# A change to a kernel

A Trainium2 kernel in Tile for eight cores. Each change is traced through the code before it is run; then its result is given, and at the end why.

## The inputs

From the reference program:

~~~python
kernel_name = 'mk_recurrent_d1_jaxref_r4_32292f'
~~~

The reference program's inputs, by name, type and shape, before any split over the cores:

~~~text
L0_attn_x: bfloat16 [1, 4096, 256]
L0_attn_ln_gamma: bfloat16 [256]
L0_attn_ln_beta: bfloat16 [256]
L0_attn_W_up: bfloat16 [256, 256]
L0_attn_b_up: bfloat16 [256]
L0_attn_conv_w: bfloat16 [128, 1, 3]
L0_attn_conv_b: bfloat16 [128]
L0_attn_W_delta: bfloat16 [128, 128]
L0_attn_b_delta: bfloat16 [128]
L0_attn_W_B: bfloat16 [128, 64]
L0_attn_W_C: bfloat16 [128, 64]
L0_attn_A_log: bfloat16 [128, 64]
L0_attn_D: bfloat16 [128]
L0_attn_W_down: bfloat16 [128, 256]
L0_attn_b_down: bfloat16 [256]
L0_ffn_gate: bfloat16 [256, 8]
L0_ffn_experts_w1: bfloat16 [8, 256, 1024]
L0_ffn_experts_w2: bfloat16 [8, 1024, 256]
L0_ffn_experts_w3: bfloat16 [8, 256, 1024]
~~~

## The kernel

This version passes the check below.

~~~python
import numpy as np
import ml_dtypes
from contextlib import ExitStack
from concourse import mybir, bass
F = mybir.dt.float32
B = mybir.dt.bfloat16
U32 = mybir.dt.uint32
A = mybir.ActivationFunctionType
O = mybir.AluOpType
ET = mybir.EngineType
G = [list(range(8))]
CAP = 160
NE = 8
BF = ml_dtypes.bfloat16
EPS = 1e-5
def input_shard_spec():
    return {"L0_attn_A_log": (("core_a", "core_b", "hbm"), None)}
def _consts():
    ident = np.eye(128)
    tri = (np.arange(128)[:, None] < np.arange(128)[None, :]).astype(np.float64)
    ones = np.ones((128, 128))
    sely = np.zeros((128, 8, 16))
    selb = np.zeros((64, 8, 128))
    for j in range(8):
        for dd in range(2):
            sely[dd * 64:(dd + 1) * 64, j, 2 * j + dd] = 1
            for q in range(4):
                selb[q * 16 + 2 * j + dd, j, dd * 64:(dd + 1) * 64] = 1
    iota = np.broadcast_to(np.arange(CAP), (128, CAP))
    c = np.concatenate([ident, tri, ones, sely.reshape(128, -1), iota], axis=1)
    return c.astype(BF), selb.reshape(64, -1).astype(BF)
def kernel(tc, ins, outs):
    nc = tc.nc
    x = ins["L0_attn_x"]
    cb_np, selb_np = _consts()
    cb_d = nc.inline_tensor(cb_np, name="cbf")
    selb_d = nc.inline_tensor(selb_np, name="selbd")
    slot = np.stack([np.arange(128), 128 + np.arange(128) % 32], axis=1)
    fconst = np.concatenate(
        [np.eye(128), np.broadcast_to(np.arange(8), (128, 8)), slot], axis=1
    ).astype(np.float32)
    cf_d = nc.inline_tensor(fconst, name="cf32")
    mask_np = np.ones((8, 128), np.float32)
    mask_np[0] = 0
    mask_d = nc.inline_tensor(mask_np, name="hmask")
    with ExitStack() as st:
        cp = st.enter_context(tc.sbuf_pool(name="cp", bufs=1))
        wp = st.enter_context(tc.sbuf_pool(name="wp", bufs=3))
        xp = st.enter_context(tc.sbuf_pool(name="xp", bufs=1))
        fst = ExitStack()
        st1 = ExitStack()
        tp = fst.enter_context(tc.sbuf_pool(name="tp", bufs=1))
        ps = st.enter_context(tc.psum_pool(name="ps", bufs=1))
        dp = st.enter_context(tc.tile_pool(name="dr", bufs=1, space=bass.MemoryType.DRAM))
        st.enter_context(tc.manual_schedule(engines={ET.Activation, ET.SP, ET.Pool, ET.DVE, ET.PE}))
        nc.scalar.preload_act_table_set("natural_log_exp_and_others")
        def bank2(name):
            return ps.tile([128, 2, 512], F, name=name, tag="Gp", bufs=3)
        pid = nc.sync.partition_id()
        xt = cp.tile([128, 6, 256], B, name="xt")
        nc.vector.memset(xt[:, 1, :], 0.0)
        nc.vector.memset(xt[:, 5, :], 0.0)
        xr = x[0].rearrange("(p r q) h -> r q p h", p=4, r=8, q=128)
        xq = x[0].rearrange("(t q) h -> t q h", q=128)
        xh = x[0, 7 * 128:31 * 128].rearrange("(p r q) h -> r p q h", p=3, r=8, q=128)
        nc.sync.dma_start(out=xt[:, 0, :], in_=xr[bass.ds(pid, 1), :, 0, :].rearrange("o q h -> (o q) h"))
        nc.sync.dma_start(out=xt[0:2, 1, :], in_=xq[bass.ds((pid + 31) % 32, 1), 126:128, :].rearrange("o q h -> (o q) h"))
        nc.sync.dma_start(out=xt[:, 2:5, :], in_=xr[bass.ds(pid, 1), :, 1:4, :].rearrange("o q p h -> (o q) p h"))
        for p in range(3):
            nc.sync.dma_start(out=xt[2 * p:2 * p + 2, 5, :], in_=xh[bass.ds(pid, 1), p, 126:128, :].rearrange("o q h -> (o q) h"))
        hm = cp.tile([128, 1], F, name="hm")
        nc.sync.dma_start(out=hm[:], in_=mask_d[bass.ds(pid, 1), :].rearrange("o q -> q o"))
        wup = tp.tile([128, 2, 256], B, name="wup")
        nc.scalar.dma_start(out=wup[:], in_=ins["L0_attn_W_up"].rearrange("(k p) d -> p k d", p=128))
        gam = cp.tile([128, 2], B, name="gam")
        bet = cp.tile([128, 2], B, name="bet")
        bup = cp.tile([128, 2], B, name="bup")
        nc.scalar.dma_start(out=gam[:], in_=ins["L0_attn_ln_gamma"].rearrange("(k p) -> p k", p=128))
        nc.scalar.dma_start(out=bet[:], in_=ins["L0_attn_ln_beta"].rearrange("(k p) -> p k", p=128))
        nc.scalar.dma_start(out=bup[:], in_=ins["L0_attn_b_up"].rearrange("(k p) -> p k", p=128))
        cf = cp.tile([128, 138], F, name="cf")
        nc.gpsimd.dma_start(out=cf[:], in_=cf_d[:, :])
        identf = cf[:, 0:128]
        iota8 = cf[:, 128:136]
        slotid = cf[:, 136:138]
        vec = cp.tile([128, 6], B, name="vec")
        nc.scalar.dma_start(out=vec[:, 0:3], in_=ins["L0_attn_conv_w"].rearrange("d o k -> d (o k)"))
        for i, nm in enumerate(("L0_attn_conv_b", "L0_attn_b_delta", "L0_attn_D")):
            (nc.gpsimd if i else nc.scalar).dma_start(out=vec[:, 3 + i:4 + i], in_=ins[nm].rearrange("(p o) -> p o", o=1))
        wdl = cp.tile([128, 128], B, name="wdl")
        nc.gpsimd.dma_start(out=wdl[:], in_=ins["L0_attn_W_delta"][:, :])
        wb2 = cp.tile([128, 2, 64], B, name="wb2")
        wc2 = cp.tile([128, 2, 64], B, name="wc2")
        nc.gpsimd.dma_start(out=wb2[:, 0, :], in_=ins["L0_attn_W_B"][:, :])
        nc.gpsimd.dma_start(out=wc2[:, 0, :], in_=ins["L0_attn_W_C"][:, :])
        selbt = cp.tile([64, 8, 128], B, name="selbt")
        nc.sync.dma_start(out=selbt[:], in_=selb_d[:, :].rearrange("p (j c) -> p j c", j=8))
        cb = cp.tile([128, 3 * 128 + 128 + CAP], B, name="cb")
        nc.sync.dma_start(out=cb[:], in_=cb_d[:, :])
        ident = cb[:, 0:128]
        tri = cb[:, 128:256]
        ones = cb[:, 256:384]
        sely = cb[:, 384:512].rearrange("p (j c) -> p j c", j=8)
        iota = cb[:, 512:512 + CAP]
        gtb = cp.tile([128, 2, 8], B, name="gtb")
        nc.sync.dma_start(out=gtb[:], in_=ins["L0_ffn_gate"].rearrange("(k p) e -> p k e", p=128))
        alog = tp.tile([8, 128], B, name="alog")
        nc.sync.dma_start(out=alog[:], in_=ins["L0_attn_A_log"].rearrange("(j dd) n -> j (dd n)", dd=2))
        w1t, w3t, w2t = {}, {}, {}
        def load_13(e):
            w1t[e] = wp.tile([128, 2, 1024], B, name="w1", tag="w1")
            w3t[e] = wp.tile([128, 2, 1024], B, name="w3", tag="w3")
            nc.sync.dma_start(out=w1t[e][:], in_=ins["L0_ffn_experts_w1"][e].rearrange("(k p) i -> p k i", p=128))
            nc.sync.dma_start(out=w3t[e][:], in_=ins["L0_ffn_experts_w3"][e].rearrange("(k p) i -> p k i", p=128))
        def load_2(e):
            w2t[e] = wp.tile([128, 8, 256], B, name="w2", tag="w2")
            nc.sync.dma_start(out=w2t[e][:], in_=ins["L0_ffn_experts_w2"][e].rearrange("(c p) h -> p c h", p=128))
        def load_w(e):
            if e < NE:
                load_13(e)
                load_2(e)
        eps = cp.tile([128, 2], F, name="eps")
        nc.vector.memset(eps[:, 0:1], EPS)
        nc.vector.memset(eps[:, 1:2], EPS * EPS)
        for h in (wb2, wc2):
            nc.gpsimd.tensor_copy(out=h[:, 1, :], in_=h[:, 0, :])
        st6 = cp.tile([128, 6, 6], F, name="st6")
        mv = cp.tile([128, 6, 2], F, name="mv")
        lnw = cp.tile([128, 6], F, name="lnw")
        rs12 = cp.tile([128, 6], F, name="rs12")
        nb12 = cp.tile([128, 6], F, name="nb12")
        yn = tp.tile([128, 6, 256], F, name="yn")
        def ln(s0, s1):
            for t in range(s0, s1):
                nc.vector.bn_stats(out=st6[:, t, :], in_=xt[:, t, :])
            for t in range(s0, s1):
                nc.vector.bn_aggr(out=mv[:, t, :], in_=st6[:, t, :])
        def ln_act(s0, s1):
            sl = slice(s0, s1)
            nc.scalar.activation(out=lnw[:, sl], in_=mv[:, sl, 1], func=A.Ln, bias=eps[:, 1:2], scale=1.0 + EPS)
            nc.scalar.activation(out=rs12[:, sl], in_=lnw[:, sl], func=A.Exp, scale=-0.5)
        def ln_norm(s0, s1, eng):
            sl = slice(s0, s1)
            nc.vector.scalar_tensor_tensor(out=nb12[:, sl], in0=mv[:, sl, 0], scalar=-1.0, in1=rs12[:, sl], op0=O.mult, op1=O.mult)
            for t in range(s0, s1):
                eng.tensor_scalar(out=yn[:, t, :], in0=xt[:, t, :], scalar1=rs12[:, t:t + 1], scalar2=nb12[:, t:t + 1], op0=O.mult, op1=O.add)
        ln(0, 2)
        ln_act(0, 2)
        gamf = cp.tile([128, 2], F, name="gamf")
        nc.vector.tensor_copy(out=gamf[:], in_=gam[:])
        wupg = cp.tile([128, 2, 256], B, name="wupg")
        for k in range(2):
            nc.vector.tensor_scalar(out=wupg[:, k, :], in0=wup[:, k, :], scalar1=gamf[:, k:k + 1], scalar2=None, op0=O.mult)
        ln_norm(0, 2, nc.vector)
        pm = ps.tile([128, 2], F, name="pm", tag="M")
        for c in range(2):
            for k in range(2):
                nc.tensor.matmul(pm[:, c:c + 1], lhsT=wup[:, k, c * 128:(c + 1) * 128], rhs=bet[:, k:k + 1], start=k == 0, stop=k == 1)
        bias_up = cp.tile([128, 2], F, name="bias_up")
        nc.vector.tensor_tensor(out=bias_up[:], in0=pm[:], in1=bup[:], op=O.add)
        vf = cp.tile([128, 6], F, name="vf")
        nc.vector.tensor_copy(out=vf[:], in_=vec[:])
        yn32 = tp.tile([128, 2, 4, 128], F, name="yn32")
        ub = cp.tile([128, 4, 128], B, name="ub")
        yb, dlt, dud, dlt_c, dud_c = {}, [], [], {}, {}
        B2 = [cp.tile([128, 8, 128], B, name=f"B2_{p}") for p in range(4)]
        C2 = [cp.tile([128, 8, 128], B, name=f"C2_{p}") for p in range(4)]
        fr = {}
        ylo = tp.tile([128, 2, 4, 128], B, name="ylo")
        def front_up(g, p0, n, slots, hs):
            y2 = bank2("yT")
            yT = [y2[:, k, 0:130 * n].rearrange("p (a b) -> p a b", a=n) for k in range(2)]
            for k in range(2):
                nc.tensor.transpose(yT[k][:, :, 0:2], yn[0:2 * n, hs, k * 128:(k + 1) * 128], identf[0:2 * n, 0:2 * n])
                for i, s in enumerate(slots):
                    nc.tensor.transpose(yT[k][:, i, 2:130], yn[:, s, k * 128:(k + 1) * 128], identf)
            ynb = cp.tile([128, 2, n, 130], B, name=f"ynb{g}")
            yb[g] = ynb
            nc.vector.tensor_copy(out=ynb[:, 0], in_=yT[0])
            nc.scalar.activation(out=ynb[:, 1], in_=yT[1], func=A.Copy)
            for k in range(2):
                nc.scalar.activation(out=yn32[:, k, p0:p0 + n], in_=yT[k][:, :, 2:130], func=A.Copy)
        def front_lo(g, p0, n):
            nc.gpsimd.tensor_tensor(out=ylo[:, :, p0:p0 + n], in0=yn32[:, :, p0:p0 + n], in1=yb[g][:, :, :, 2:130], op=O.subtract)
        def front_conv(g, p0, n):
            ynb = yb[g]
            lp = bank2("lp")[:, 0, 0:130 * n].rearrange("p (a b) -> p a b", a=n)
            for k in range(2):
                nc.tensor.matmul(lp, lhsT=wupg[:, k, 0:128], rhs=ynb[:, k], start=k == 0, stop=k == 1)
            fr[g, 3] = lp
        def front_conv2(g, p0, n):
            lp = fr[g, 3]
            lf = tp.tile([128, n, 130], F, name=f"lf{g}")
            c1 = tp.tile([128, n, 128], F, name=f"c1{g}")
            fr[g, 4] = (lf, c1)
            if g == 1:
                nc.scalar.activation(out=lf[:], in_=lp, func=A.Identity, bias=bias_up[:, 0:1])
                nc.scalar.activation(out=c1[:], in_=lf[:, :, 2:130], func=A.Identity, scale=vf[:, 2:3], bias=vf[:, 3:4])
        def front_conv3(g, p0, n):
            lp = fr[g, 3]
            lf, c1 = fr[g, 4]
            if g == 0:
                nc.vector.tensor_scalar(out=lf[:], in0=lp, scalar1=bias_up[:, 0:1], scalar2=None, op0=O.add)
                nc.vector.tensor_scalar(out=lf[:, 0, 0:2], in0=lf[:, 0, 0:2], scalar1=hm[:], scalar2=None, op0=O.mult)
                nc.vector.tensor_scalar(out=c1[:], in0=lf[:, :, 2:130], scalar1=vf[:, 2:3], scalar2=vf[:, 3:4], op0=O.mult, op1=O.add)
            nc.vector.scalar_tensor_tensor(out=c1[:], in0=lf[:, :, 1:129], scalar=vf[:, 1:2], in1=c1[:], op0=O.mult, op1=O.add)
            nc.vector.scalar_tensor_tensor(out=c1[:], in0=lf[:, :, 0:128], scalar=vf[:, 0:1], in1=c1[:], op0=O.mult, op1=O.add)
            eu = tp.tile([128, n, 128], F, name=f"eu{g}")
            nc.vector.tensor_scalar(out=eu[:], in0=c1[:], scalar1=-80.0, scalar2=None, op0=O.max)
            nc.scalar.activation(out=eu[:], in_=eu[:], func=A.Exp, scale=-1.0)
            nc.scalar.activation(out=eu[:], in_=eu[:], func=A.Ln, bias=1.0)
            nc.scalar.activation(out=eu[:], in_=eu[:], func=A.Exp, scale=-1.0)
            fr[g, 0] = (c1, eu)
        def front_u(g, p0, n):
            c1, eu = fr[g, 0]
            u = ub[:, p0:p0 + n, :]
            nc.vector.tensor_tensor(out=u, in0=c1[:], in1=eu[:], op=O.mult)
        def front_delta(g, p0, n):
            u = ub[:, p0:p0 + n, :]
            z2 = bank2("zb")
            z3 = bank2("zc")
            zd, bps = (z2[:, k, 0:128 * n].rearrange("p (a b) -> p a b", a=n) for k in range(2))
            cps = z3[:, 0, 0:128 * n].rearrange("p (a b) -> p a b", a=n)
            nc.tensor.matmul(zd, lhsT=wdl[:], rhs=u, start=True, stop=True)
            nc.tensor.matmul(bps, lhsT=wb2[:].rearrange("p a b -> p (a b)"), rhs=u, start=True, stop=True)
            nc.tensor.matmul(cps, lhsT=wc2[:].rearrange("p a b -> p (a b)"), rhs=u, start=True, stop=True)
            fr[g, 2] = (zd, bps, cps)
        def front_delta2(g, p0, n):
            u = ub[:, p0:p0 + n, :]
            zd, bps, cps = fr[g, 2]
            az = tp.tile([128, n, 128], F, name=f"az{g}")
            nc.scalar.activation(out=az[:], in_=zd, func=A.Abs, bias=vf[:, 4:5])
            nc.scalar.activation(out=az[:], in_=az[:], func=A.Exp, scale=-1.0)
            nc.scalar.activation(out=az[:], in_=az[:], func=A.Ln, bias=1.0)
            dlf = tp.tile([128, n, 128], F, name=f"dlf{g}")
            b2l = tp.tile([128, n, 128], B, name=f"b2l{g}")
            if g == 1:
                nc.scalar.activation(out=dlf[:], in_=zd, func=A.Relu, bias=vf[:, 4:5])
                nc.scalar.activation(out=b2l[:], in_=bps, func=A.Copy)
            else:
                nc.vector.tensor_scalar(out=dlf[:], in0=zd, scalar1=vf[:, 4:5], scalar2=0.0, op0=O.add, op1=O.max)
                nc.vector.tensor_copy(out=b2l[:], in_=bps)
            c2l = tp.tile([128, n, 128], B, name=f"c2l{g}")
            nc.scalar.activation(out=c2l[:], in_=cps, func=A.Copy)
            nc.vector.tensor_tensor(out=dlf[:], in0=dlf[:], in1=az[:], op=O.add)
            dul = tp.tile([128, n, 128], B, name=f"dul{g}")
            nc.vector.tensor_tensor(out=dul[:], in0=dlf[:], in1=u, op=O.mult)
            hl = tp.tile([128, 2, n, 128], B, name=f"hl{g}")
            nc.vector.tensor_copy(out=hl[:, 0], in_=dlf[:])
            nc.vector.tensor_tensor(out=hl[:, 1], in0=dlf[:], in1=hl[:, 0], op=O.subtract)
            fr[g, 1] = (b2l, c2l, dul, hl)
        exd = {}
        dus = tp.tile([16, 1, 8, 128], B, name="dus")
        for g, (p0, n) in enumerate(((0, 1), (1, 3))):
            exd[g] = (cp.tile([64, n, 8, 128], B, name=f"dlt{g}"), dp.tile([16, n, 8, 128], B, name=f"dud{g}"))
            for i in range(n):
                dlt_c[p0 + i] = (exd[g][0], i)
                dud_c[p0 + i] = (exd[g][1], i)
        def ex_outs(g, p0, n):
            return ([dus[:]] if g == 0 else []) + [exd[g][0][:], exd[g][1][:]] + [B2[p][:] for p in range(p0, p0 + n)] + [C2[p][:] for p in range(p0, p0 + n)]
        def ex_send(cc, g, p0, n):
            dl_t, du_t = exd[g]
            b2l, c2l, dul, hl = fr[g, 1]
            pat = "R (S a) q c -> S a q R c"
            S = cc.sems
            i1 = 0
            ib, ic = [], []
            def bc(i):
                ib.append(cc.remote_dma_broadcast_einops(B2[p0 + i][:], b2l[:, i], remote_sem=S[2 + 2 * i], repeat="R p c -> S p R c"))
                ic.append(cc.remote_dma_broadcast_einops(C2[p0 + i][:], c2l[:, i], remote_sem=S[3 + 2 * i], repeat="R p c -> S p R c"))
            if g == 0:
                bc(0)
            for q in range(4):
                i1 += cc.remote_dma_broadcast_einops(dl_t[16 * q:16 * q + 16], hl[:, q % 2], remote_sem=S[1], rearrange=pat)
            if g == 0:
                i2 = cc.remote_dma_broadcast_einops(dus[:], dul[:], remote_sem=S[4], rearrange=pat)
            i0 = cc.remote_dma_broadcast_einops(du_t[:], dul[:], remote_sem=S[0], rearrange=pat)
            if g == 1:
                for i in range(n):
                    bc(i)
            cc.wait_inc(S[0], i0, acquire=[du_t[:]])
            cc.wait_inc(S[1], i1, acquire=[dl_t[:]])
            if g == 0:
                cc.wait_inc(S[4], i2, acquire=[dus[:]])
            for i in range(n):
                cc.wait_inc(S[2 + 2 * i], ib[i], acquire=[B2[p0 + i][:]])
                cc.wait_inc(S[3 + 2 * i], ic[i], acquire=[C2[p0 + i][:]])
        with tc.collective(replica_groups=G, shared_outs=ex_outs(0, 0, 1), sems=5) as cc:
            front_up(0, 0, 1, [0], 1)
            ln(2, 4)
            front_conv(0, 0, 1)
            front_conv2(0, 0, 1)
            front_conv3(0, 0, 1)
            ln(4, 6)
            ln_act(2, 6)
            front_u(0, 0, 1)
            ln_norm(2, 6, nc.gpsimd)
            front_delta(0, 0, 1)
            front_delta2(0, 0, 1)
            ex_send(cc, 0, 0, 1)
        pa = ps.tile([128, 8], B, name="pa", tag="M")
        nc.tensor.transpose(pa[:, 0:8], alog[:], ident[0:8, 0:8])
        aneg = cp.tile([128, 8], F, name="aneg")
        nc.scalar.activation(out=aneg[:], in_=pa[:], func=A.Exp)
        nc.vector.tensor_scalar(out=aneg[:], in0=aneg[:], scalar1=-1.0, scalar2=None, op0=O.mult)
        last = cp.tile([128, 8], F, name="last")
        dub, dAs, ypsd, bs = {}, {}, {}, {}
        def load_du(p, q):
            du_t, i = dud_c[p]
            t = xp.tile([128, 2, 1024], B, name="dub", tag="dub", bufs=4)
            dub[p, q] = t
            for dd in range(2):
                src = du_t[:].rearrange("(j dd) q r c -> dd q j (r c)", dd=2)[dd:dd + 1, i, 2 * q:2 * q + 2, :]
                nc.sync.dma_start(out=t[64 * dd:64 * dd + 64], in_=src.broadcast_to((64, 2, 1024)))
        def ex(s):
            p, j = divmod(s, 8)
            dl_t, i = dlt_c[p]
            dA = xp.tile([128, 1024], F, name="dA", tag="dA", bufs=7)
            dAs[s] = dA
            dl = bank2("dl")
            for hh in range(2):
                nc.tensor.matmul(dl[:, hh, :], lhsT=selbt[32 * hh:32 * hh + 32, j, :], rhs=dl_t[32 * hh:32 * hh + 32, i, 4 * hh:4 * hh + 4, :],
                                 start=True, stop=True, tile_position=(32 * hh, 0))
            nc.scalar.activation(out=dA[:], in_=dl[:].rearrange("p a b -> p (a b)"), func=A.Exp, scale=aneg[:, j:j + 1])
        def bstep(s):
            p, j = divmod(s, 8)
            b = xp.tile([128, 1024], B, name="b", tag="b", bufs=4)
            bs[s] = b
            if s < 1:
                t = bank2("dup")
                for hh in range(2):
                    nc.tensor.matmul(t[:, hh, :], lhsT=selbt[0:16, j, :], rhs=dus[:, 0, 4 * hh:4 * hh + 4, :], start=True, stop=True)
                nc.vector.tensor_tensor(out=b[:], in0=B2[p][:].rearrange("p a b -> p (a b)"), in1=t[:].rearrange("p a b -> p (a b)"), op=O.mult)
                return
            nc.gpsimd.tensor_tensor(out=b[:], in0=B2[p][:].rearrange("p a b -> p (a b)"), in1=dub[p, j // 2][:, j % 2, :], op=O.mult)
        hs, chs = {}, {}
        PCH = (4, 5, 6, 8, 10, 11, 12, 14, 16, 17, 18, 20, 22, 23, 25, 27)
        def hstep(s):
            p, j = divmod(s, 8)
            h = xp.tile([128, 1024], B, name="h", tag="h", bufs=3)
            hs[s] = h
            nc.vector.tensor_tensor_scan(out=h[:], data0=dAs[s][:], data1=bs[s][:], initial=0.0 if p == 0 else last[:, j:j + 1], op0=O.mult, op1=O.add)
        def chstep(s):
            p, j = divmod(s, 8)
            h = hs[s]
            if p < 3:
                nc.vector.tensor_copy(out=last[:, j:j + 1], in_=h[:, 1023:1024])
            ch = xp.tile([128, 1024], B, name="ch", tag="ch", bufs=3)
            chs[s] = ch
            eng = nc.gpsimd if s in PCH else nc.vector
            eng.tensor_tensor(out=ch[:], in0=C2[p][:].rearrange("p a b -> p (a b)"), in1=h[:], op=O.mult)
        def ystep(s):
            p, j = divmod(s, 8)
            if j == 0:
                ypsd[p] = ps.tile([128, 512], F, name="yps", tag="M" if p % 2 else "Y", bufs=1)
            for hh in range(2):
                nc.tensor.matmul(ypsd[p][32 * hh:32 * hh + 16, :], lhsT=sely[:, j, :], rhs=chs[s][:, hh * 512:(hh + 1) * 512],
                                 start=j == 0, stop=j == 7, tile_position=(0, 32 * hh))
        nex, nb, nl = [0], [0], [0]
        ysb, yT_in = {}, {}
        def yevac(p):
            y = xp.tile([16, 8, 128], B, name="ysb", tag="ysb", bufs=1)
            for hh in range(2):
                if p == 3 and hh == 1:
                    nc.vector.tensor_copy(out=y[:, 4:8, :], in_=ypsd[p][32:48, :].rearrange("p (a b) -> p a b", a=4))
                    continue
                nc.scalar.activation(out=y[:, 4 * hh:4 * hh + 4, :], in_=ypsd[p][32 * hh:32 * hh + 16, :].rearrange("p (a b) -> p a b", a=4), func=A.Copy)
            ysb[p] = y
        def LD(k=1):
            for _ in range(k):
                if nl[0] < 16:
                    load_du(nl[0] // 4, nl[0] % 4)
                    nl[0] += 1
        def E(k=1):
            for _ in range(k):
                if nex[0] < 32:
                    ex(nex[0])
                    nex[0] += 1
        def bpre(k):
            while nb[0] < min(32, k):
                bstep(nb[0])
                nb[0] += 1
        def slot(s, nE=0, units=(), pe=(), mid=(), b=3):
            if s % 2 == 1 and s > 2:
                LD()
            bpre(s + b)
            if s < 32:
                hstep(s)
            for u in units:
                unit_mm(*u)
            E(nE)
            if 11 <= s < 28 and s % 8 == 3:
                yevac(s // 8 - 1)
            if 0 <= s - 3 < 32:
                ystep(s - 3)
            for f in pe:
                f()
            if 0 <= s - 1 < 32:
                chstep(s - 1)
            if 11 <= s < 28 and s % 8 == 3:
                send_y(s // 8 - 1)
            for u in units:
                unit_hid(*u)
            for f in mid:
                f()
        def send_y(p):
            yr = cp.tile([128, 128], B, name=f"yr{p}")
            with tc.collective(replica_groups=G, shared_outs=[yr[:]], sems=1) as cc:
                i = cc.remote_dma_broadcast_einops(yr[:], ysb[p][:], remote_sem=cc.sems[0], rearrange="R a S c -> S (R a) c")
                cc.wait_inc(cc.sems[0], i, acquire=[yr[:]])
            yT_in[p] = yr
        load_w(0)
        LD(4)
        load_w(1)
        load_w(2)
        TS = [0, 2, 3, 4]
        cc1 = st1.enter_context(tc.collective(replica_groups=G, shared_outs=ex_outs(1, 1, 3), sems=8))
        front_up(1, 1, 3, [2, 3, 4], 5)
        front_lo(0, 0, 1)
        front_lo(1, 1, 3)
        E(1)
        bpre(1)
        front_conv(1, 1, 3)
        front_conv2(1, 1, 3)
        E(1)
        slot(0, 0, mid=(lambda: front_conv3(1, 1, 3), lambda: bpre(2)), b=1)
        lg = ps.tile([128, 4, 8], F, name="lg", tag="M")
        for p in range(4):
            for k in range(2):
                hi = yb[0][:, k, 0, 2:130] if p == 0 else yb[1][:, k, p - 1, 2:130]
                nc.tensor.matmul(lg[:, p, :], lhsT=hi, rhs=gtb[:, k, :], start=k == 0, stop=False)
                nc.tensor.matmul(lg[:, p, :], lhsT=ylo[:, k, p, :], rhs=gtb[:, k, :], start=False, stop=k == 1)
        lnv = cp.tile([128, 6], F, name="lnv")
        rstd1 = cp.tile([128, 6], F, name="rstd1")
        std2 = cp.tile([128, 6], F, name="std2")
        nc.scalar.activation(out=lnv[:], in_=mv[:, :, 1], func=A.Ln, bias=eps[:, 0:1])
        nc.scalar.activation(out=rstd1[:], in_=lnv[:], func=A.Exp, scale=-0.5)
        nc.scalar.activation(out=std2[:], in_=lnw[:], func=A.Exp, scale=0.5)
        nb1 = cp.tile([128, 6], F, name="nb1")
        nc.vector.scalar_tensor_tensor(out=nb1[:], in0=mv[:, :, 0], scalar=-1.0, in1=rstd1[:], op0=O.mult, op1=O.mult)
        xnb = cp.tile([128, 4, 256], B, name="xnb")
        for p in range(4):
            s = TS[p]
            nc.gpsimd.tensor_scalar(out=xnb[:, p, :], in0=xt[:, s, :], scalar1=rstd1[:, s:s + 1], scalar2=nb1[:, s:s + 1], op0=O.mult, op1=O.add)
        E(1)
        slot(1, 0, b=2)
        front_u(1, 1, 3)
        front_delta(1, 1, 3)
        nc.vector.tensor_tensor(out=std2[:], in0=std2[:], in1=rstd1[:], op=O.mult)
        L = lg
        m8 = cp.tile([128, 4, 8], F, name="m8")
        ix = cp.tile([128, 4, 8], U32, name="ix")
        for p in range(4):
            nc.vector.max(out=m8[:, p, :], in_=L[:, p, :])
            nc.vector.max_index(out=ix[:, p, :], in_max=m8[:, p, :], in_values=L[:, p, :])
        ixf = cp.tile([128, 4, 2], F, name="ixf")
        nc.vector.tensor_copy(out=ixf[:], in_=ix[:, :, 0:2])
        oh = [cp.tile([128, 4, 8], F, name=f"oh{i}") for i in range(2)]
        i8b = iota8.unsqueeze(1).broadcast_to((128, 4, 8))
        for i in range(2):
            nc.vector.tensor_tensor(out=oh[i][:], in0=i8b, in1=ixf[:, :, i:i + 1].broadcast_to((128, 4, 8)), op=O.is_equal)
        sel = cp.tile([128, 4, 8], B, name="sel")
        nc.vector.tensor_tensor(out=sel[:], in0=oh[0][:], in1=oh[1][:], op=O.add)
        dm = cp.tile([128, 4], F, name="dm")
        nc.vector.tensor_tensor(out=dm[:], in0=m8[:, :, 1], in1=m8[:, :, 0], op=O.subtract)
        nc.vector.tensor_tensor(out=dm[:, 0:1], in0=dm[:, 0:1], in1=std2[:, 0:1], op=O.mult)
        nc.vector.tensor_tensor(out=dm[:, 1:4], in0=dm[:, 1:4], in1=std2[:, 2:5], op=O.mult)
        w12 = cp.tile([128, 2, 4], F, name="w12")
        e2 = cp.tile([128, 4], F, name="e2")
        nc.scalar.activation(out=e2[:], in_=dm[:], func=A.Exp)
        pp = ps.tile([128, 4, 8], F, name="pp", tag="M")
        for p in range(4):
            for p2 in range(p + 1):
                nc.tensor.matmul(pp[:, p, :], lhsT=tri if p2 == p else ones, rhs=sel[:, p2, :], start=p2 == 0, stop=p2 == p)
        slot(2, 0, b=3)
        front_delta2(1, 1, 3)
        E(1)
        bpre(7)
        ex_send(cc1, 1, 1, 3)
        st1.close()
        nc.vector.tensor_scalar(out=w12[:, 0, :], in0=e2[:], scalar1=1.0, scalar2=None, op0=O.add)
        nc.vector.reciprocal(out=w12[:, 0, :], in_=w12[:, 0, :])
        nc.vector.tensor_tensor(out=w12[:, 1, :], in0=e2[:], in1=w12[:, 0, :], op=O.mult)
        for i in range(2):
            nc.vector.tensor_tensor(out=oh[i][:], in0=oh[i][:], in1=w12[:, i, :].unsqueeze(2).broadcast_to((128, 4, 8)), op=O.mult)
        tokw = cp.tile([128, 4, 8], F, name="tokw")
        nc.vector.tensor_tensor(out=tokw[:], in0=oh[0][:], in1=oh[1][:], op=O.add)
        pos = cp.tile([128, 4, 8], F, name="pos")
        nc.vector.scalar_tensor_tensor(out=pos[:], in0=pp[:], scalar=1.0, in1=sel[:], op0=O.add, op1=O.mult)
        nc.vector.tensor_scalar(out=pos[:], in0=pos[:], scalar1=-1.0, scalar2=None, op0=O.add)
        slot(3, 2)
        tokwb = cp.tile([128, 4, 8], B, name="tokwb")
        nc.vector.tensor_copy(out=tokwb[:], in_=tokw[:])
        posd = dp.tile([32, 128], B, name="posd")
        ptp = ps.tile([32, 128], F, name="ptp", tag="M")
        nc.tensor.transpose(ptp[:], pos[:].rearrange("p a b -> p (a b)"), identf)
        ptb = cp.tile([32, 128], B, name="ptb")
        nc.vector.tensor_copy(out=ptb[:], in_=ptp[:])
        sr = cp.tile([128, 4, 128], B, name="sr")
        us = cp.tile([128, 4, 128], B, name="us")
        def right():
            rp = bank2("rp")[:, 0, :].rearrange("p (a b) -> p a b", a=4)
            for g, (a, b) in enumerate(((0, 1), (1, 4))):
                for k in range(2):
                    nc.tensor.matmul(rp[:, a:b, :], lhsT=wupg[:, k, 128:256], rhs=yb[g][:, k, :, 2:130], start=k == 0, stop=k == 1)
            nc.scalar.activation(out=sr[:], in_=rp, func=A.Silu, bias=bias_up[:, 1:2])
        def mkus():
            nc.vector.scalar_tensor_tensor(out=us[:], in0=ub[:], scalar=vf[:, 5:6], in1=sr[:], op0=O.mult, op1=O.mult)
        fst.close()
        sp = st.enter_context(tc.sbuf_pool(name="sp", bufs=1, reuse_waits="tile"))
        PT = sp.tile([128, NE, 2, 4, 128], B, name="PT")
        eo = sp.tile([128, NE, 2, 256], B, name="eo")
        wsf = cp.tile([128, NE, 2], F, name="wsf")
        xg, hid = {}, {}
        UN = [(0, 1, 2), (3, 4, 5), (6, 7)]
        Pd = {}
        def mkP(e):
            P = sp.tile([128, 4, CAP], B, name="P", tag="P", bufs=2)
            for p in range(4):
                nc.vector.tensor_scalar(out=P[:, p, :], in0=iota, scalar1=pos[:, p, e:e + 1], scalar2=None, op0=O.is_equal)
            Pd[e] = P
        def gather(e):
            P = Pd[e]
            xgw = bank2("xgp")[:, 0, :]
            xgp = xgw[:, 0:2 * CAP].rearrange("p (a b) -> p a b", a=2)
            wsp = xgw[:, 2 * CAP:2 * CAP + 2]
            for hk in range(2):
                for p in range(4):
                    nc.tensor.matmul(xgp[:, hk, :], lhsT=xnb[:, p, hk * 128:(hk + 1) * 128], rhs=P[:, p, :], start=p == 0, stop=p == 3)
            xg[e] = sp.tile([128, 2, CAP], B, name="xg", tag="xg", bufs=2)
            for p in range(4):
                nc.tensor.matmul(wsp[:, 0:1], lhsT=P[:, p, 0:128], rhs=tokwb[:, p, e:e + 1], start=p == 0, stop=p == 3)
            for p in range(4):
                for c in range(4):
                    nc.tensor.matmul(wsp[32 * c:32 * c + 32, 1:2], lhsT=P[:, p, 128:160], rhs=tokwb[:, p, e:e + 1], start=p == 0, stop=p == 3, tile_position=(0, 32 * c))
            nc.scalar.activation(out=xg[e][:], in_=xgp, func=A.Copy)
            nc.scalar.activation(out=wsf[:, e, :], in_=wsp, func=A.Copy)
            hid[e] = sp.tile([128, 8, CAP], B, name="hid", tag="hid", bufs=2)
        upd = {}
        def unit_mm(e, i):
            ics = UN[i]
            n = len(ics)
            gu = bank2("gu")
            gp, up = (gu[:, k, 0:3 * CAP].rearrange("p (a b) -> p a b", a=3) for k in range(2))
            for dst, w in ((gp, w1t[e]), (up, w3t[e])):
                for a, ic in enumerate(ics):
                    for k in range(2):
                        nc.tensor.matmul(dst[:, a, :], lhsT=w[:, k, ic * 128:(ic + 1) * 128], rhs=xg[e][:, k, :], start=k == 0, stop=k == 1)
            sg = sp.tile([128, 3, CAP], B, name="sg", tag="sg", bufs=2)
            nc.scalar.activation(out=sg[:, 0:n], in_=gp[:, 0:n], func=A.Silu)
            upd[e, i] = (sg, up)
        def unit_hid(e, i):
            ics = UN[i]
            n = len(ics)
            sg, up = upd.pop((e, i))
            nc.vector.tensor_tensor(out=hid[e][:, ics[0]:ics[0] + n, :], in0=sg[:, 0:n], in1=up[:, 0:n], op=O.mult)
        def down(e):
            ep = bank2("ep")
            for ic in range(8):
                nc.tensor.matmul(ep[:, 0, 0:256], lhsT=hid[e][:, ic, 0:128], rhs=w2t[e][:, ic, :], start=ic == 0, stop=ic == 7)
            for h in range(2):
                for c in range(4):
                    nc.tensor.matmul(ep[32 * c:32 * c + 32, 1, 0:256], lhsT=hid[e][:, 4 * h + c, 128:160], rhs=w2t[e][:, 4 * h + c, :], start=h == 0, stop=h == 1, tile_position=(0, 32 * c))
            for b in range(2):
                nc.scalar.activation(out=eo[:, e, b, :], in_=ep[:, b, 0:256], func=A.Copy, scale=wsf[:, e, b:b + 1])
        def mkPT(e):
            for b in range(2):
                nc.vector.tensor_scalar(out=PT[:, e, b], in0=posB[:, :, e, :], scalar1=slotid[:, b:b + 1], scalar2=None, op0=O.is_equal)
        gb = sp.tile([128, 4, 256], B, name="gb")
        def mkzero():
            nc.gpsimd.memset(ffx[:], 0.0)
        fpt = []
        def combine(*es):
            def run():
                if not fpt:
                    fpt.append(bank2("fp"))
                    for a in range(2):
                        nc.tensor.matmul(fpt[0][:, a, :], lhsT=ident, rhs=ffx[:, 2 * a:2 * a + 2, :].rearrange("p a b -> p (a b)"), start=True, stop=False)
                fp = fpt[0][:].rearrange("p a (b c) -> p (a b) c", b=2)
                for e in es:
                    for p in range(4):
                        for b in range(2):
                            nc.tensor.matmul(fp[:, p, :], lhsT=PT[:, e, b, p, :], rhs=eo[:, e, b, :], start=False, stop=False)
            return run
        def combine_end():
            fp = fpt[0][:].rearrange("p a (b c) -> p (a b) c", b=2)
            for a in range(2):
                nc.tensor.matmul(fpt[0][:, a, :], lhsT=ident, rhs=ffx[:, 2 * a:2 * a + 2, :].rearrange("p a b -> p (a b)"), start=False, stop=True)
            nc.scalar.activation(out=gb[:], in_=fp, func=A.Silu)
        fin = {}
        def final_a(ps_):
            n = len(ps_)
            sl = slice(ps_[0], ps_[0] + n)
            op = bank2("op")[:].rearrange("p a (b c) -> p (a b) c", b=2)
            fin[n] = op
            gts = []
            for p in ps_:
                gt = sp.tile([128, 128], B, name=f"gt{p}")
                nc.vector.tensor_tensor(out=gt[:], in0=yT_in[p][:], in1=sr[:, p], op=O.mult)
                gts.append(gt)
            for i, p in enumerate(ps_):
                nc.tensor.matmul(op[:, i, :], lhsT=us[:, p], rhs=wdn[:], start=True, stop=False)
                nc.tensor.matmul(op[:, i, :], lhsT=ident, rhs=xnb[:, p, :], start=False, stop=False)
                nc.tensor.matmul(op[:, i, :], lhsT=ones[0:1, :], rhs=bdn[:], start=False, stop=False)
                nc.tensor.matmul(op[:, i, :], lhsT=gts[i][:], rhs=wdn[:], start=False, stop=True)
        def final_b(ps_, evs, cc, sems):
            n = len(ps_)
            sl = slice(ps_[0], ps_[0] + n)
            of = sp.tile([128, n, 256], F, name=f"of{n}")
            ob = sp.tile([128, n, 256], B, name=f"ob{n}")
            nc.vector.tensor_tensor(out=of[:], in0=fin[n][:, 0:n], in1=gb[:, sl, :], op=O.mult)
            xs = xt[:, TS[ps_[0]], :].unsqueeze(1) if n == 1 else None
            if n == 1:
                nc.vector.tensor_tensor(out=ob[:], in0=of[:], in1=xs, op=O.add)
            else:
                nc.vector.tensor_tensor(out=ob[:, 0], in0=of[:, 0], in1=xt[:, 0, :], op=O.add)
                nc.vector.tensor_tensor(out=ob[:, 1:3], in0=of[:, 1:3], in1=xt[:, 2:4, :], op=O.add)
            inc = [cc.remote_dma_broadcast_einops(ev[:], ob[:, i], remote_sem=sems[i], repeat="R p c -> S p R c") for i, ev in enumerate(evs)]
            for i, ev in enumerate(evs):
                cc.wait_inc(sems[i], inc[i], acquire=[ev[:]])
        def store(ps_, evs):
            for p, ev in zip(ps_, evs):
                nc.sync.dma_start(out=outs[0][0].rearrange("(p r q) h -> p q r h", p=4, r=8)[p], in_=ev[:])
        wdn = cp.tile([128, 256], B, name="wdn")
        nc.sync.dma_start(out=wdn[:], in_=ins["L0_attn_W_down"][:, :])
        bdn = cp.tile([1, 256], B, name="bdn")
        nc.sync.dma_start(out=bdn[:], in_=ins["L0_attn_b_down"].rearrange("(o h) -> o h", o=1))
        def W(s0, e0, first=(), mid=()):
            slot(s0, 0, ((e0, 0), (e0, 1), (e0, 2)), pe=first, mid=mid)
            if e0 + 3 < NE:
                load_13(e0 + 3)
            slot(s0 + 1, 0, ((e0 + 1, 0), (e0 + 1, 1), (e0 + 1, 2)), pe=(dn(e0),))
            if e0 + 4 < NE:
                load_13(e0 + 4)
        def dn(e):
            def run():
                down(e)
                if e + 3 < NE:
                    load_2(e + 3)
            return run
        def ga(e):
            return lambda: gather(e)
        def mp(*es):
            return lambda: [mkP(e) for e in es if e < NE]
        def pt(*es):
            return lambda: [mkPT(e) for e in es]
        ffx = sp.tile([128, 4, 256], B, name="ffx")
        posB = sp.tile([128, 4, 8, 128], B, name="posB")
        def ldpos():
            nc.scalar.dma_start(out=posd[:], in_=ptb[:])
            nc.sync.dma_start(out=posB[:], in_=posd[:].rearrange("(o p e) c -> o p e c", o=1, p=4).broadcast_to((128, 4, 8, 128)))
        mkP(0)
        mkP(1)
        slot(4, 3, pe=(ga(0), ga(1)))
        W(5, 0, (right,), (mkus,))
        slot(7, 2, pe=(dn(1), ldpos), mid=(mp(2),))
        slot(8, 1, pe=(ga(2),), mid=(mp(3),))
        slot(9, 2, pe=(ga(3),))
        W(10, 2)
        slot(12, 2, pe=(dn(3),), mid=(mp(4),))
        slot(13, 1, pe=(ga(4),), mid=(mp(5), pt(0)))
        slot(14, 2, pe=(ga(5),), mid=(pt(1),))
        W(15, 4)
        slot(17, 2, pe=(dn(5),), mid=(mp(6),))
        slot(18, 1, pe=(ga(6),), mid=(mp(7), pt(2)))
        slot(19, 2, pe=(ga(7),), mid=(pt(3),))
        W(20, 6, (), (mkzero,))
        slot(22, 2, pe=(dn(7), combine(0, 1)), mid=(pt(4), pt(5)))
        slot(23, 2, pe=(combine(2, 3),), mid=(pt(6),))
        slot(24, 2, pe=(combine(4, 5),), mid=(pt(7),))
        slot(25, 2, pe=(combine(6, 7),))
        slot(26, 2, pe=())
        slot(27, 2, pe=(combine_end,))
        evs = [wp.tile([128, 8, 256], B, name="w2", tag="w2") for _ in range(3)] + [wp.tile([128, 8, 256], B, name="w1", tag="w1")]
        yr3 = cp.tile([128, 128], B, name="yr3")
        with tc.collective(replica_groups=G, shared_outs=[yr3[:]] + [ev[:] for ev in evs], sems=5) as cc:
            slot(28, mid=(lambda: final_a((0, 1, 2)),))
            slot(29, mid=(lambda: final_b((0, 1, 2), evs[0:3], cc, cc.sems[0:3]),))
            slot(30)
            slot(31)
            store((0, 1, 2), evs[0:3])
            slot(32)
            slot(33)
            slot(34)
            yevac(3)
            i = cc.remote_dma_broadcast_einops(yr3[:], ysb[3][:], remote_sem=cc.sems[4], rearrange="R a S c -> S (R a) c")
            cc.wait_inc(cc.sems[4], i, acquire=[yr3[:]])
            yT_in[3] = yr3
            final_a((3,))
            final_b((3,), evs[3:4], cc, cc.sems[3:4])
        store((3,), evs[3:4])
~~~

## The check

Each version is built for the chip and then run in the instruction-level simulator with its race detector on. The run must end, and the outputs must be finite and agree with the reference within bounds. A version can fail by a data race, a semaphore race, a deadlock, NaN or inf, wrong values, a read of memory that it has not written, or a refusal by the build. The simulator fills memory that was never written with NaN and refuses most reads of bytes that still belong to an earlier tile. Tile gives a tile its slot at its first write; tiles of one tag take their slots in the order in which the code first writes them, while other ready work may be reordered; a deadlock over slots is found when the kernel is built. The race detector takes semaphore waits and drains, with what follows from them, as order. Queue order serves between TensorE's matmuls and transposes, except in the row-tile case below; on another engine it does not order a compute instruction's write after an earlier compute instruction's read, whatever the distance. It also counts as data races, when nothing orders them, two engines on one PSUM bank and 32-partition quadrant, reads included; two matmuls from different row tiles of one tiling mode into one bank and quadrant; and two Pool instructions in which different Q7 cores both read or both write the same 16 partitions, the cores being counted from each operand's start partition. A wait on an engine's compute instruction covers its earlier compute instructions. Most reads of SBUF or PSUM bytes last written under another tensor's name are refused, padding included.

## Change 1, to the kernel above

~~~diff
--- before.py
+++ after.py
@@ -472,6 +472,9 @@
         for p in range(4):
             for p2 in range(p + 1):
                 nc.tensor.matmul(pp[:, p, :], lhsT=tri if p2 == p else ones, rhs=sel[:, p2, :], start=p2 == 0, stop=p2 == p)
+        cntp = ps.tile([128, 8], F, name="cntp", tag="M")
+        for p in range(4):
+            nc.tensor.matmul(cntp[:], lhsT=ones, rhs=sel[:, p, :], start=p == 0, stop=p == 3)
         slot(2, 0, b=3)
         front_delta2(1, 1, 3)
         E(1)
@@ -488,6 +491,9 @@
         pos = cp.tile([128, 4, 8], F, name="pos")
         nc.vector.scalar_tensor_tensor(out=pos[:], in0=pp[:], scalar=1.0, in1=sel[:], op0=O.add, op1=O.mult)
         nc.vector.tensor_scalar(out=pos[:], in0=pos[:], scalar1=-1.0, scalar2=None, op0=O.add)
+        cnt = cp.tile([1, 9], mybir.dt.int32, name="cnt")
+        nc.vector.tensor_copy(out=cnt[:, 0:8], in_=cntp[0:1, :])
+        nc.vector.tensor_reduce(out=cnt[:, 8:9], in_=cntp[0:1, :], op=O.max, axis=mybir.AxisListType.X)
         slot(3, 2)
         tokwb = cp.tile([128, 4, 8], B, name="tokwb")
         nc.vector.tensor_copy(out=tokwb[:], in_=tokw[:])
@@ -587,6 +593,62 @@
             for a in range(2):
                 nc.tensor.matmul(fpt[0][:, a, :], lhsT=ident, rhs=ffx[:, 2 * a:2 * a + 2, :].rearrange("p a b -> p (a b)"), start=False, stop=True)
             nc.scalar.activation(out=gb[:], in_=fp, func=A.Silu)
+        ov = []
+        def overflow(e, c):
+            posk = sp.tile([128, 4], F, name="posk")
+            nc.vector.tensor_scalar(out=posk[:], in0=pos[:, :, e], scalar1=-float(CAP + 128 * c), scalar2=None, op0=O.add)
+            P = sp.tile([128, 4, CAP], B, name="P", tag="P", bufs=2)
+            for p in range(4):
+                nc.vector.tensor_scalar(out=P[:, p, 0:128], in0=iota[:, 0:128], scalar1=posk[:, p:p + 1], scalar2=None, op0=O.is_equal)
+            w1 = wp.tile([128, 2, 1024], B, name="w1", tag="w1")
+            w3 = wp.tile([128, 2, 1024], B, name="w3", tag="w3")
+            w2 = wp.tile([128, 8, 256], B, name="w2", tag="w2")
+            nc.sync.dma_start(out=w1[:], in_=ins["L0_ffn_experts_w1"][e].rearrange("(k p) i -> p k i", p=128))
+            nc.sync.dma_start(out=w3[:], in_=ins["L0_ffn_experts_w3"][e].rearrange("(k p) i -> p k i", p=128))
+            nc.sync.dma_start(out=w2[:], in_=ins["L0_ffn_experts_w2"][e].rearrange("(c p) h -> p c h", p=128))
+            t = ov[0]
+            for hk in range(2):
+                for p in range(4):
+                    nc.tensor.matmul(t[:, 0, 128 * hk:128 * hk + 128], lhsT=xnb[:, p, hk * 128:(hk + 1) * 128], rhs=P[:, p, 0:128], start=p == 0, stop=p == 3)
+            for p in range(4):
+                nc.tensor.matmul(t[:, 0, 256:257], lhsT=P[:, p, 0:128], rhs=tokwb[:, p, e:e + 1], start=p == 0, stop=p == 3)
+            for p in range(4):
+                nc.tensor.matmul(t[:, 1, 128 * p:128 * p + 128], lhsT=P[:, p, 0:128], rhs=ident, start=True, stop=True)
+            xo = sp.tile([128, 2, CAP], B, name="xg", tag="xg", bufs=2)
+            wso = sp.tile([128, 1], F, name="wso")
+            nc.scalar.activation(out=xo[:, :, 0:128], in_=t[:, 0, 0:256].rearrange("p (a b) -> p a b", a=2), func=A.Copy)
+            nc.scalar.activation(out=wso[:], in_=t[:, 0, 256:257], func=A.Copy)
+            po = sp.tile([128, 4, CAP], B, name="P", tag="P", bufs=2)
+            nc.scalar.activation(out=po[:, :, 0:128], in_=t[:, 1, :].rearrange("p (a b) -> p a b", a=4), func=A.Copy)
+            ho = sp.tile([128, 8, CAP], B, name="hid", tag="hid", bufs=2)
+            for ics in UN:
+                n = len(ics)
+                gu = ov[1]
+                for k2, w in enumerate((w1, w3)):
+                    for a, ic in enumerate(ics):
+                        for k in range(2):
+                            nc.tensor.matmul(gu[:, k2, 128 * a:128 * a + 128], lhsT=w[:, k, ic * 128:(ic + 1) * 128], rhs=xo[:, k, 0:128], start=k == 0, stop=k == 1)
+                sg = sp.tile([128, 3, CAP], B, name="sg", tag="sg", bufs=2)
+                g3 = gu[:, :, 0:128 * n].rearrange("p k (a b) -> p k a b", a=n)
+                nc.scalar.activation(out=sg[:, 0:n, 0:128], in_=g3[:, 0], func=A.Silu)
+                nc.vector.tensor_tensor(out=ho[:, ics[0]:ics[0] + n, 0:128], in0=sg[:, 0:n, 0:128], in1=g3[:, 1], op=O.mult)
+            ep = ov[0]
+            for ic in range(8):
+                nc.tensor.matmul(ep[:, 0, 0:256], lhsT=ho[:, ic, 0:128], rhs=w2[:, ic, :], start=ic == 0, stop=ic == 7)
+            eoo = sp.tile([128, 256], B, name="eoo")
+            nc.scalar.activation(out=eoo[:], in_=ep[:, 0, 0:256], func=A.Copy, scale=wso[:])
+            cm = ov[1][:].rearrange("p a (b c) -> p (a b) c", b=2)
+            for p in range(4):
+                nc.tensor.matmul(cm[:, p, :], lhsT=po[:, p, 0:128], rhs=eoo[:], start=True, stop=True)
+            nc.vector.tensor_tensor(out=ffx[:], in0=ffx[:], in1=cm, op=O.add)
+        def overflows():
+            ov.extend([bank2("ov0"), bank2("ov1")])
+            with tc.If(nmax > CAP):
+                for e in range(NE):
+                    ne = nc.values_load(cnt[0:1, e:e + 1], min_val=0, max_val=512)
+                    for c in range(3):
+                        with tc.If(ne > CAP + 128 * c):
+                            overflow(e, c)
         fin = {}
         def final_a(ps_):
             n = len(ps_)
@@ -649,6 +711,7 @@
         def ldpos():
             nc.scalar.dma_start(out=posd[:], in_=ptb[:])
             nc.sync.dma_start(out=posB[:], in_=posd[:].rearrange("(o p e) c -> o p e c", o=1, p=4).broadcast_to((128, 4, 8, 128)))
+        nmax = nc.values_load(cnt[0:1, 8:9], min_val=0, max_val=512)
         mkP(0)
         mkP(1)
         slot(4, 3, pe=(ga(0), ga(1)))
@@ -670,6 +733,7 @@
         slot(24, 2, pe=(combine(4, 5),), mid=(pt(7),))
         slot(25, 2, pe=(combine(6, 7),))
         slot(26, 2, pe=())
+        overflows()
         slot(27, 2, pe=(combine_end,))
         evs = [wp.tile([128, 8, 256], B, name="w2", tag="w2") for _ in range(3)] + [wp.tile([128, 8, 256], B, name="w1", tag="w1")]
         yr3 = cp.tile([128, 128], B, name="yr3")
~~~

### Trace

1. Hunks in order.
 - Hunk 1: `cntp`, [128, 8] fp32, PSUM tag "M" (one buffer), four matmuls after the `pp` matmuls.
 - Hunk 2: `cnt`, [1, 9] int32 in SBUF, filled by two VectorE reads of `cntp[0:1, :]`.
 - Hunk 3: `overflow` and `overflows`: tags "P", "w1", "w3", "w2", "xg", "hid", "sg"; new tiles `posk`, `wso`, `eoo`; two "Gp" tiles in `ov`; a read-modify-write of `ffx`.
 - Hunk 4: `nmax = nc.values_load(cnt[0:1, 8:9], ...)` before `mkP(0)`.
 - Hunk 5: `overflows()` between `slot(26)` and `slot(27)`.

2. Tag "M" order is now pm, pa, lg, pp, cntp, ptp, yps(1), yps(3). The first `cntp` matmul needs the bank that `pp` holds. The last reader of `pp` is `scalar_tensor_tensor(out=pos[:], in0=pp[:], ...)`, written later in the code, after `slot(2)`, `front_delta2`, `E(1)`, `bpre(7)` and `st1.close()`. Question: does TensorE stand at `cntp` while VectorE needs something behind it?

3. TensorE work behind `cntp` and before `pos` in the code: `slot(2)` has nE=0 and `ystep(-1)` is skipped, so only the following `E(1)`, which is ex(3), remains. VectorE work before `pos`: `hstep(2)`, `chstep(1)`, the `front_delta2(1)` operations, the `w12` and `tokw` chain.
 - `hstep(2)` needs dA of s=2; three `E(1)` calls before `slot(1)` already issued ex 0, 1 and 2.
 - `chstep(1)` needs h of s=1 and `C2[0]`.
 - `front_delta2` needs zd, bps and cps, whose matmuls stand before `pp`, and ScalarE operations issued ahead of ex(3)'s Exp.
 - `w12` needs `e2`, earlier on ScalarE.
 - GpSimd's bstep 3 to 6 need `dub` and, for the four "b" buffers, hstep 0 to 2 only.
 None needs ex(3). VectorE reaches `pos`, frees the bank, and `cntp` runs.

4. Could the builder still object because the freeing read comes later in the code? The passing kernel has that form: in `W(5, 0, (right,), ...)` three `gu` tiles fill the three "Gp" buffers, then `right` writes `rp`, while `unit_hid`, which frees the `gu` tiles, is issued after it. So engines keep separate orders there, which answers the concern. The difference here is that `cntp` is written inside the `cc1` collective and `pos` comes after `st1.close()`. The printed `ex_send` waits acquire only du, dl, B2 and C2 tiles; no printed line holds VectorE for TensorE. What the closing of a collective emits is not shown.

5. The `cnt` copies follow both `pos` operations and wait for `cntp`; `hstep(3)` stands behind them. `ptp` is first written after `slot(3)`, so `cntp` is released in time. Every `cnt` element has a writer: 0:8 by the copy, 8:9 by the reduce. The reads are single PSUM inputs, allowed for VectorE by the Trainium skill's PSUM page, and outputs are SBUF int32. Counts of at most 512 convert exactly. The reduction is a max, so nothing is summed into a narrow type.

6. The `nmax` load waits on VectorE's reduce. On SP, GpSimd, ScalarE and TensorE it stands after the work of `slot(3)`. VectorE's path to the reduce needs only earlier instructions of those queues (step 3). No cycle.

7. "Gp" at `overflows()`: `fpt` holds one buffer from `slot(22)` until `combine_end` in `slot(27)`, leaving two. Exponent steps: 4 before `slot(3)`, then 6, 9, 11, 12, 14, 16, 17, 19, 21, 22, 24, 26, 28, 30, and 32 at `slot(25)`. No `dl` tile is needed afterwards, and the two `ov` tiles fit. `right`, `gather`, `unit_mm` and `down` are finished by `slot(22)`. After the branch, `op` needs a buffer and `ov` has no later use.

8. Weight and work tags inside the branch: experts 5 to 7 are consumed by `slot(22)`, so "w1", "w3" and "w2" are free; "P", "xg", "hid" and "sg" are likewise consumed. `P` and `po` are two tiles of a two-buffer tag: P is read by the gather matmuls and the identity products, and po is written from `t[:, 1, :]`. The next trip's P takes the buffer of the finished P. Only 0:128 of these tiles is written and only 0:128 read, so unwritten columns are never touched.

9. PSUM in `overflow`: bank 0 of ov0 takes columns 0:256 and 256:257 in groups that run one after another, none interleaved, so a later `start` clearing bits harms no unfinished sum. In the `gu` loop ScalarE reads `g3[:, 0]` in one bank and VectorE `g3[:, 1]` in the other, and the latter waits for `sg`. Reuse of ov1 by the next `ics` is a tracked dependency on the same tile.

10. Values. `posk` is pos - 160 - 128c; unselected tokens hold -1 and never match. Three chunks cover up to 544. `P.T @ ident` yields slot by token, the right lhsT for the combine. `ffx` is zeroed in `slot(21)` or before it by `mkzero`; `combine(0, 1)` adds zeros, and `combine_end` adds `ffx` again after the branch. The overflow contribution therefore enters once. If no count exceeds 160, `ffx` stays zero and the old result stands.

11. Is `mkzero` surely before the read? `W(20, 6, (), (mkzero,))` passes it as mid of `slot(20)`, not `slot(21)`; that corrects step 10 and is earlier still.

12. Ordering around the branch: the VectorE update of `ffx` follows TensorE's read in `combine(0, 1)` and precedes `combine_end`; both are accesses to one Tile tile. `evs` then take "w2" and "w1" after the branch's tiles, and the collective starts after `slot(27)`.

13. Space: growth is `cnt`, `posk`, `wso` and `eoo`, about 0.6 KiB. The pools come to roughly 45 + 37 + 68 + 55 thousand bytes, about 205 thousand of about 212,800, so the margin exceeds 5 KiB.

14. Forecast. The riskiest new access is the `cntp` write into the bank of `pp`; it is closed because no VectorE work before `pos` uses ex(3), the sole TensorE work behind `cntp`. Remaining doubt lies in the conditional blocks under the manual schedule and the collective's close, which no printed line settles. A pass is expected.

Verdict before the run: it passes the check (chance of passing: 64 in 100).

### Result

The version passed the check.

## Why change 1 passed

A near version deadlocked:

~~~text
concourse.bass_interp.DeadlockException: Deadlock detected!
Tile oxg_1929 (needed by I-1900, BassTileConditionalBlock from kernel.py::644) is waiting for a slot of tag 'Gp' of pool 'ps' (bufs=3); only 1 of that tag's slots is held (by fp_1752), but this control-flow block can't start until as many are free as its body uses.
If the tiles on a line above must be live at the same time, raise bufs= for their tag or give some of them another tag.
Core 0, ins I-4390, InstTensorTensor from kernel.py::335 deadlocked waiting for instruction I-1900, BassTileConditionalBlock from kernel.py::644 to start in instruction I-4390
[cut]
~~~

From that version to this one:

~~~diff
--- before.py
+++ after.py
@@ -594,4 +594,5 @@
                 nc.tensor.matmul(fpt[0][:, a, :], lhsT=ident, rhs=ffx[:, 2 * a:2 * a + 2, :].rearrange("p a b -> p (a b)"), start=False, stop=True)
             nc.scalar.activation(out=gb[:], in_=fp, func=A.Silu)
+        ov = []
         def overflow(e, c):
             posk = sp.tile([128, 4], F, name="posk")
@@ -606,5 +607,5 @@
             nc.sync.dma_start(out=w3[:], in_=ins["L0_ffn_experts_w3"][e].rearrange("(k p) i -> p k i", p=128))
             nc.sync.dma_start(out=w2[:], in_=ins["L0_ffn_experts_w2"][e].rearrange("(c p) h -> p c h", p=128))
-            t = bank2("oxg")
+            t = ov[0]
             for hk in range(2):
                 for p in range(4):
@@ -623,5 +624,5 @@
             for ics in UN:
                 n = len(ics)
-                gu = bank2("ogu")
+                gu = ov[1]
                 for k2, w in enumerate((w1, w3)):
                     for a, ic in enumerate(ics):
@@ -632,14 +633,15 @@
                 nc.scalar.activation(out=sg[:, 0:n, 0:128], in_=g3[:, 0], func=A.Silu)
                 nc.vector.tensor_tensor(out=ho[:, ics[0]:ics[0] + n, 0:128], in0=sg[:, 0:n, 0:128], in1=g3[:, 1], op=O.mult)
-            ep = bank2("oep")
+            ep = ov[0]
             for ic in range(8):
                 nc.tensor.matmul(ep[:, 0, 0:256], lhsT=ho[:, ic, 0:128], rhs=w2[:, ic, :], start=ic == 0, stop=ic == 7)
             eoo = sp.tile([128, 256], B, name="eoo")
             nc.scalar.activation(out=eoo[:], in_=ep[:, 0, 0:256], func=A.Copy, scale=wso[:])
-            cm = bank2("ocm")[:].rearrange("p a (b c) -> p (a b) c", b=2)
+            cm = ov[1][:].rearrange("p a (b c) -> p (a b) c", b=2)
             for p in range(4):
                 nc.tensor.matmul(cm[:, p, :], lhsT=po[:, p, 0:128], rhs=eoo[:], start=True, stop=True)
             nc.vector.tensor_tensor(out=ffx[:], in0=ffx[:], in1=cm, op=O.add)
         def overflows():
+            ov.extend([bank2("ov0"), bank2("ov1")])
             with tc.If(nmax > CAP):
                 for e in range(NE):
~~~

The easiest place to break is `with tc.If(nmax > CAP):`. `overflows()` stands between `slot(26)` and `slot(27)`, while `fpt` holds one of three "Gp" buffers from `combine(0, 1)` until `combine_end`, which follows the block. Two buffers remain.

The line that keeps this right is `ov.extend([bank2("ov0"), bank2("ov1")])`. Every `overflow` uses only `ov[0]` and `ov[1]`, so the block's body touches two tiles of the tag, and all 32 `ex` calls are issued by `slot(25)`, so no other user of the tag needs a buffer until `op` in `slot(28)`, after the block.

The near version called `bank2` six times per `overflow`: "oxg", three "ogu", "oep" and "ocm". Its message states the deciding rule: the block "can't start until as many are free as its body uses". Only `fp_1752` held a slot, so two were free; the demand was likely three, the whole tag, though the message does not print that number. `fp` is released only by work after the block, so neither could go first. Two shared tiles lower the demand to the two buffers that are free.

The near version's deadlock was found at build time, so it gave no program for a chip. This version on a chip: not run.

The trace in hindsight. The forecast was right. Step 7 decided it: one "Gp" buffer held by `fpt`, two left, two `ov` tiles; its count of `ex` steps to 32 at `slot(25)` recounts correctly. It reasoned from live tiles; the message adds that a conditional block needs its body's slots free before it starts.



Step 14 put the greatest risk at `cntp`; the near run shows that the block's slot demand was the place that breaks.

The pass settles the doubts of steps 4 and 14 for the build and simulator: closing `cc1` while `cntp` waits for `pp`, and conditional blocks under the manual schedule. Both rested on behaviour not printed. Whether the test's inputs ever enter an `overflow` arm is not shown.

To carry over. When a conditional block is added while a tile of a shared tag stays live across it, count the slots of that tag that the whole body uses against those free at its start. Tiles reused one after another under separate names may each add to that demand, as the near version's message shows.
